# A change to a kernel

A Trainium2 kernel in raw Bass. Each change is traced through the code before it is run; then its result is given, and at the end why.

## The inputs

From the reference program:

~~~python
kernel_name = 'mk_xattn_ffn_d1_seqx_r8_5c8827'
~~~

The reference program's inputs, by name, type and shape:

~~~text
x: float32 [1, 1024, 128]
ctx_1024: float32 [1, 6404, 128]
L0_xattn_w_cq: float32 [128]
L0_xattn_b_cq: float32 []
L0_xattn_w_c: float32 [128]
L0_xattn_b_c: float32 []
L0_xattn_w_q: float32 [128]
L0_xattn_b_q: float32 []
L0_xattn_W_l: float32 [128, 512]
L0_xattn_b_l: float32 [128]
L0_ffn_wr: float32 [128, 8]
L0_ffn_br: float32 [8]
L0_ffn_w1: float32 [8, 128, 512]
L0_ffn_b1: float32 [8, 512]
L0_ffn_w2: float32 [8, 512, 128]
L0_ffn_b2: float32 [8, 128]
~~~

## The kernel

This version passes the check below. Parts that the changes do not touch are left out, as marked.

~~~python
import concourse.bass as bass
from concourse import mybir
from contextlib import ExitStack
import math
F32 = mybir.dt.float32
F16 = mybir.dt.float16
I32 = mybir.dt.int32
ACT = mybir.ActivationFunctionType
ALU = mybir.AluOpType
AX = mybir.AxisListType
P = 128
def build(nc, x, ctxT, ctx, w_cq, w_c, w_q, b3, wlT, b_l, wr, br, w1, b1, w2, b2, out):
    N, D = x.shape
    Q = ctx.shape[0]
    E, _, F = w1.shape
    T = N // P
    QT = -(-Q // P)
    QF = Q // P
    QTAIL = Q - QF * P
    QP = QT * P
    FC = F // P
    CH = 512
    NCH = -(-Q // CH)
    GR = 2 * CH
    NG = -(-Q // GR)
    TW = GR // P
    TAILP = QP - (NG - 1) * GR
    GS = 16.0
    LIFT = 14 * math.log(2.0)
    EPS = 1e-5
    WC = E * F // (T // 2)
    NB = T + E - 1
    ROUTE_CONSTS = 17
    ROW = 2 * D + 1
    NOWHERE = 1 << 20
    RING = 3
    XRE = E * F + (F + D) + (F + D) // 2
    LAG = 4
    def cols(k, size):
        return k * size, min((k + 1) * size, Q)
    def tiles(e):
        return range(e * TW, min((e + 1) * TW, QT))
    es = ExitStack()
    with es:
        def sb(name, shape, dt=F32):
            return es.enter_context(nc.sbuf_tensor(name, shape, dt))
        def sem(name):
            return es.enter_context(nc.semaphore(name))
        c_sb = sb("c_sb", [P, T, D])
        cT = sb("cT", [P, N])
        gh = sb("gh", [P, N], F16)
        gl = sb("gl", [P, N], F16)
        stageT = sb("stageT", [P, Q])
        w1p = sb("w1p", [P, 2, E * F], F16)
# ... lines 55 to 58 left out
        S = sb("S", [P, Q])
# ... lines 60 to 62 left out
        PT = sb("PT", [P, 2 * QT, P], F16)
        a_sb = sb("a_sb", [P, N])
        g32 = a_sb
        idf = sb("idf", [P, P])
        ones = sb("ones", [P, P])
# ... lines 68 to 78 left out
        otmp = sb("otmp", [P, D])
        vecs = sb("vecs", [P, 4])
        vecs16 = sb("vecs16", [P, 2])
        b3s = sb("b3s", [3, 1])
        b3r = sb("b3r", [3, T])
# ... lines 84 to 103 left out
        before = sb("before", [P, P], F16)
# ... lines 105 to 115 left out
        def carve(n, dt=F32):
            at[0] += n
            return S[:, at[0] - n:at[0]].bitcast(dt) if dt != F32 else S[:, at[0] - n:at[0]]
# ... lines 119 to 137 left out
        yt = stageT[:, RING * D:2 * RING * D].rearrange("p (r d) -> p r d", d=D)
        x_sb = Pf[:, 0, :].rearrange("p (t d) -> p t d", d=D)
        b12f = stageT[0:40, E * F:E * F + F + D]
        b12t = stageT[0:40, E * F + F + D:E * F + F + D + (F + D) // 2].bitcast(F16)
        psS = [es.enter_context(nc.psum_tensor(f"psS{i}", [P, GR], F32)) for i in range(3)]
        psX = es.enter_context(nc.psum_tensor("psX", [P, CH], F32))
        psO = es.enter_context(nc.psum_tensor("psO", [P, CH], F32))
        psA = [psO, psX]
        x_landed = sem("x_landed")
        x_re_landed = sem("x_re_landed")
        x_re_ready = sem("x_re_ready")
        small_landed = sem("small_landed")
        qT_landed = [sem(f"qT_landed{n}") for n in range(NG)]
        qn_landed = [sem(f"qn_landed{n}") for n in range(NG)]
        qtail_landed = sem("qtail_landed")
        late_landed = sem("late_landed")
        w1_landed = sem("w1_landed")
        w2_landed = [sem(f"w2_landed{k}") for k in range(T // 2)]
        out_landed = sem("out_landed")
        consts_ready = sem("consts_ready")
        tail_zeroed = sem("tail_zeroed")
        var_ready = sem("var_ready")
        sqrt_ready = sem("sqrt_ready")
        c_ready = sem("c_ready")
        cT_in_psum = sem("cT_in_psum")
        g_ready = sem("g_ready")
        cT_ready = sem("cT_ready")
        qTh_ready = sem("qTh_ready")
        qTl_ready = sem("qTl_ready")
        qTl_pool_ready = sem("qTl_pool_ready")
        qnh_ready = sem("qnh_ready")
        qn_ready = sem("qn_ready")
        scores_in_psum = sem("scores_in_psum")
        scores_out = sem("scores_out")
        max_parts = sem("max_parts")
        negb_ready = sem("negb_ready")
        exp_done = sem("exp_done")
        pT_landed = [sem(f"pT_landed{e}") for e in range(NG)]
        high_done = sem("high_done")
        low_done = sem("low_done")
        low_pool_done = sem("low_pool_done")
        pv_done = sem("pv_done")
        o_small = sem("o_small")
        o_out = sem("o_out")
        row_term_in_psum = sem("row_term_in_psum")
        row_term_ready = sem("row_term_ready")
        m1_ready = sem("m1_ready")
        m1T_in_psum = sem("m1T_in_psum")
        m2_ready = sem("m2_ready")
        top_in_psum = sem("top_in_psum")
        nM_ready = sem("nM_ready")
        eb_ready = sem("eb_ready")
        q2c_in_psum = sem("q2c_in_psum")
        wc2_ready = sem("wc2_ready")
# ... lines 192 to 200 left out
        dve_chain = sem("dve_chain")
# ... lines 202 to 213 left out
        rest_landed = sem("rest_landed")
        xT_in_psum = sem("xT_in_psum")
        xT_high = sem("xT_high")
        xT_low = sem("xT_low")
        h_in_psum = sem("h_in_psum")
        gelu_done = sem("gelu_done")
        h_high = sem("h_high")
        h_low = sem("h_low")
        y_in_psum = sem("y_in_psum")
        y_part = sem("y_part")
        y_ready = sem("y_ready")
        y_landed = [sem(f"y_landed{i}") for i in range(RING)]
        xs = nc.dram_tensor("rows_by_expert", [NB * P, ROW], F32).ap()
        block = es.enter_context(nc.Block())
        psH = [psS[i][:, 0:CH] for i in range(RING)]
        psY = [psS[i][:, CH:CH + 2 * D] for i in range(RING)]
        psXT = [psX, psO, psX]
        H = T // 2
        GROUPS = ((0, H), (H, T - 1), (T - 1, T))
        TURNS = ((0, H), (H, T - 2), (T - 2, T - 1), (T - 1, T))
        aT_psum = [psS[2][:, 0:CH], psS[2][:, CH:GR], psS[2][:, CH:GR], psO[:, 0:P]]
        z_psum = [psS[0][:, 0:CH], psS[1][:, 0:CH], psO[:, P:P + D]]
        x2T_psum = [psS[2][:, 0:CH], psS[2][:, CH:GR]]
        cT_psum = [psO, psX]
        router_psum = psS[0][:, CH:CH + T * E]
        rank_psum, count_psum = psS[0][:, 0:T * E], psS[1][:, 0:E]
        POOL_LOW = (3, 5)
        DVE_LOW = [n for n in range(NG) if n not in POOL_LOW]
        def ctx_rows(n):
            j0, j1 = n * 8, min(n * 8 + 8, QT)
            return stageN[:, j0 * D:j1 * D].rearrange("p (j d) -> p j d", d=D), j0, j1
        LOW_POOL = (3,)
        LOW_DVE = [e for e in range(NG) if e not in LOW_POOL]
        def wait_low(eng, t, e):
            if isinstance(t, int) and t == T - 1:
                eng.wait_ge(low_done, t * len(LOW_DVE) + e + 1)
            elif e in LOW_POOL:
                eng.wait_ge(low_pool_done, t * len(LOW_POOL) + LOW_POOL.index(e) + 1)
            else:
                eng.wait_ge(low_done, t * len(LOW_DVE) + LOW_DVE.index(e) + 1)
        def piece(e):
            n, w = len(tiles(e)), cols(e, GR)[1] - e * GR
            buf = Phl[:, e % 3, :, :] if e < NG - 1 else Ptail[:, :, :]
            return (buf.rearrange("p a w -> p (a w)"), buf[:, 0, 0:w], buf[:, 1, 0:w],
                    PT[:, 2 * e * TW:2 * e * TW + 2 * n, :])
        @block.sync
        def _(sp):
            sp.dma_start(x_sb[:, :, :], x.rearrange("(t p) d -> p t d", p=P)).then_inc(x_landed, 16)
            for n in range(NG):
                a, b = cols(n, GR)
                sp.dma_start(stageT[:, a:b], ctxT[:, a:b]).then_inc(qT_landed[n], 16)
            for n in range(NG):
                j0, j1 = n * 8, min(n * 8 + 8, QF)
# ... lines 267 to 271 left out
            sp.wait_ge(qTl_ready, len(DVE_LOW))
            sp.wait_ge(qTl_pool_ready, len(POOL_LOW))
            sp.dma_start(stageT[:, 0:E * F].rearrange("p (e f) -> p e f", f=F),
                         w1.rearrange("e h f -> h e f")).then_inc(w1_landed, 16)
# ... lines 276 to 279 left out
            def transpose(t, e, has_prev):
                wait_low(sp, t, e)
                if has_prev:
                    sp.wait_ge(pv_done, (t - 1) * NG + e + 1)
                else:
                    sp.wait_ge(qn_ready, e + 1)
                src, _, _, dst = piece(e)
                sp.dma_start_transpose(dst, src).then_inc(pT_landed[e], 16)
# ... lines 288 to 304 left out
            with sp.Fori(0, NB // RING - 1) as k:
                for i in range(RING):
                    sp.wait_ge(xT_in_psum, k * RING + i + 1)
                    sp.dma_start(xblk[:, i, :],
                                 xs[bass.ds((k * RING + RING + i) * P, P), 0:D]).then_inc(x_blk_landed[i], 16)
        NSMALL = 6
        NLATE = 2
        @block.gpsimd
        def _(pool):
            nc.gpsimd.memset(idf[:, :], 0.0).then_inc(consts_ready, 1)
            nc.gpsimd.memset(ones[:, :], 1.0).then_inc(consts_ready, 1)
            pool.wait_ge(consts_ready, 2)
            nc.gpsimd.affine_select(out=idf[:, :], in_=idf[:, :], compare_op=ALU.not_equal, fill=1.0, base=0,
                                    pattern=[[-1, P]], channel_multiplier=1).then_inc(consts_ready, 1)
            nc.gpsimd.memset(stageN[:, QF * D:QT * D], 0.0).then_inc(tail_zeroed, 1)
            nc.gpsimd.memset(Ptail[:, :, :], 0.0).then_inc(consts_ready, 1)
            for n in POOL_LOW:
                a, b = cols(n, GR)
                pool.wait_ge(qTh_ready, n + 1)
                nc.gpsimd.tensor_tensor(qTl[:, a:b], stageT[:, a:b], qTh[:, a:b],
                                        ALU.subtract).then_inc(qTl_pool_ready, 1)
            for n in range(NG):
                pool.wait_ge(qnh_ready, n + 1)
                src, j0, j1 = ctx_rows(n)
                nc.gpsimd.tensor_tensor(qn[:, j0:j1, 1, :], src, qn[:, j0:j1, 0, :],
                                        ALU.subtract).then_inc(qn_ready, 1)
            step = [0]
            def then(ins):
                step[0] += 1
                ins.then_inc(route_consts, 1)
                pool.wait_ge(route_consts, step[0])
            def numbers(dst, n, pattern, base=0):
                then(nc.gpsimd.iota(ints[:, 0:n], pattern=pattern, base=base, channel_multiplier=0))
                then(nc.gpsimd.tensor_copy(dst, ints[:, 0:n]))
            numbers(iota_e[:, :], E, [[1, E]])
            numbers(kedge[:, :, :].rearrange("p e k -> p (e k)"), E * T, [[0, E], [P, T]])
            numbers(slot_no[:, :, :].rearrange("p b e -> p (b e)"), NB * E, [[P, NB], [0, E]])
            then(nc.gpsimd.memset(tri[:, :, :], float(P)))
            then(nc.gpsimd.affine_select(out=tri[:, :, :], in_=tri[:, :, :], compare_op=ALU.is_gt, fill=0.0, base=0,
                                         pattern=[[1, E], [-1, E]], channel_multiplier=0))
            then(nc.gpsimd.memset(ones16[:, :], 1.0))
            then(nc.gpsimd.affine_select(out=before[:, :], in_=ones16[:, :], compare_op=ALU.is_gt, fill=0.0, base=0,
                                         pattern=[[1, P]], channel_multiplier=-1))
            then(nc.gpsimd.iota(token[:, :], pattern=[[P, T]], base=0, channel_multiplier=1))
            def low_piece(t, e):
                pool.wait_ge(high_done, t * NG + e + 1)
                _, hi, lo, _ = piece(e)
                nc.gpsimd.tensor_tensor(lo, Pf[:, e % 3, 0:hi.shape[1]], hi, ALU.subtract).then_inc(low_pool_done, 1)
            for e in LOW_POOL:
                low_piece(0, e)
            pool.wait_ge(b12_landed, 64)
            then(nc.gpsimd.memset(b12[:, :], 0.0))
            then(nc.gpsimd.tensor_copy(b12[0:E, :], b12f[0:E, :]))
            then(nc.gpsimd.tensor_copy(b12t[32:32 + E, :], b12f[32:32 + E, :]))
            nc.gpsimd.tensor_tensor(b12[32:32 + E, :], b12f[32:32 + E, :], b12t[32:32 + E, :],
                                    ALU.subtract).then_inc(b12_ready, 1)
            pool.wait_ge(b12_ready, 1)
            nc.gpsimd.memset(empty[:, :], 0.0).then_inc(empty_ready, 1)
            pool.wait_ge(empty_ready, 1)
            nc.gpsimd.iota(empty[:, 2 * D:ROW].bitcast(I32), pattern=[[0, 1]], base=NOWHERE,
                           channel_multiplier=0).then_inc(empty_ready, 1)
            then(nc.gpsimd.memset(pick[:, :, :], 0.0))
            for r in (0, 32):
                then(nc.gpsimd.affine_select(out=pick[:, :, :], in_=pick[:, :, :], compare_op=ALU.not_equal, fill=1.0,
                                             base=-r, pattern=[[-1, E], [0, P]], channel_multiplier=1))
            def split(n, parts, landed):
                k = n if parts is w1p else n - H
                at = k * WC if isinstance(n, int) else pool.snap(k * WC, min_val=0, max_val=E * F - WC)
                src = stageT[:, bass.ds(at, WC)]
                pool.wait_ge(landed, 16)
                nc.gpsimd.tensor_copy(parts[:, 0, bass.ds(at, WC)], src).then_inc(w_high, 1)
                pool.wait_ge(w_high, n + 1)
                nc.gpsimd.tensor_tensor(parts[:, 1, bass.ds(at, WC)], src,
                                        parts[:, 0, bass.ds(at, WC)], ALU.subtract).then_inc(w_low, 1)
            def beside(t, parts, landed):
                for e in LOW_POOL:
                    low_piece(t, e)
                split(t - 1, parts, landed)
            for e in LOW_POOL:
                low_piece(1, e)
            pool.wait_ge(x_re_landed, 16)
            pool.wait_ge(small_landed, 16 * NSMALL)
            nc.gpsimd.tensor_tensor(x_re, x_re, blr[:, :].unsqueeze(1).broadcast_to([P, T, D]),
                                    ALU.add).then_inc(x_re_ready, 1)
            split(0, w1p, w1_landed)
            with pool.Fori(2, H + 1) as t:
                beside(t, w1p, w1_landed)
            for t in range(H + 1, T - 1):
                beside(t, w2p, w2_landed[t - 1 - H])
            for n in range(T - 2, T):
                split(n, w2p, w2_landed[n - H])
            pool.wait_ge(x2n_ready, T)
            nc.gpsimd.tensor_copy(pay[:, :, 2 * D:ROW].bitcast(I32), token[:, :].unsqueeze(2)).then_inc(tokens_ready, 1)
            pool.wait_ge(tokens_ready, 1)
            pool.wait_ge(slots_emptied, 16 * (NB // RING))
            pool.wait_ge(pos_ready, 1)
            for t in range(T):
                pool.indirect_dma_start(out=xs, out_offset=bass.IndirectOffsetOnAxis(ap=pos[:, t:t + 1], axis=0),
                                        in_=pay[:, t, :], in_offset=None).then_inc(rows_sent, 16)
            for b in range(NB):
                i = b % RING
                pool.wait_ge(y_ready, b + 1)
                pool.indirect_dma_start(out=out, out_offset=bass.IndirectOffsetOnAxis(ap=ids[:, i:i + 1], axis=0),
                                        in_=yf[:, i, :], in_offset=None, bounds_check=N - 1,
                                        oob_is_err=False).then_inc(y_landed[i], 16)
            for i in range(RING):
                pool.wait_ge(y_landed[i], 16 * (NB // RING))
        @block.scalar
        def _(act):
            for i, v in enumerate((w_cq, w_q, w_c)):
                act.dma_start(vecs[:, i:i + 1], v.rearrange("(p o) -> p o", o=1)).then_inc(small_landed, 16)
            act.dma_start(b3s[:, :], b3.rearrange("(p o) -> p o", o=1)).then_inc(small_landed, 16)
            act.dma_start(blr[:, :], b_l.rearrange("(o d) -> o d", o=1).broadcast_to([P, D])).then_inc(small_landed, 16)
            act.dma_start(brs[:, :], br.rearrange("(o d) -> o d", o=1).broadcast_to([P, E])).then_inc(small_landed, 16)
            act.dma_start(wrs[:, :], wr).then_inc(late_landed, 16)
            def deviation(n, t0, t1):
                act.wait_ge(var_ready, n)
                nc.scalar.activation(sc1[:, t0:t1], sc2[:, t0:t1], ACT.Sqrt).then_inc(sqrt_ready, 1)
            deviation(1, 0, T)
            for n in range(NG):
                a, b = cols(n, GR)
                act.wait_ge(qT_landed[n], 16)
                nc.scalar.copy(qTh[:, a:b], stageT[:, a:b]).then_inc(qTh_ready, 1)
            for n in range(NG):
                act.wait_ge(qn_landed[n], 16)
                if n == NG - 1:
                    act.wait_ge(qtail_landed, 16)
                src, j0, j1 = ctx_rows(n)
                nc.scalar.copy(qn[:, j0:j1, 0, :], src).then_inc(qnh_ready, 1)
            def exp_piece(t, e):
                a, b = cols(e, GR)
                if e == 0:
                    act.wait_ge(negb_ready, t + 1)
                if e >= 3:
                    wait_low(act, t, e - 3)
                elif not isinstance(t, int):
                    wait_low(act, t - 1, (NG - 1, 4, 5)[e])
                nc.scalar.activation(Pf[:, e % 3, 0:b - a], S[:, a:b], ACT.Exp, bias=negb[:, bass.ds(t, 1)],
                                     accum_out=Lp[:, bass.ds(t * NG + e, 1)]).then_inc(exp_done, 1)
            def high(t, e, has_prev):
                act.wait_ge(exp_done, t * NG + e + 1)
                if e == NG - 1 and has_prev:
                    act.wait_ge(pT_landed[e], 16 * t)
                elif e == NG - 1:
                    act.wait_ge(consts_ready, 4)
                elif e >= 3:
                    act.wait_ge(pT_landed[e - 3], 16 * (t + 1))
                elif has_prev:
                    act.wait_ge(pT_landed[e + 3], 16 * t)
                _, hi, _, _ = piece(e)
                nc.scalar.copy(hi, Pf[:, e % 3, 0:hi.shape[1]]).then_inc(high_done, 1)
            def step(t, has_prev):
                for e in range(NG):
                    exp_piece(t, e)
                    high(t, e, has_prev)
            step(0, False)
            with act.Fori(1, T - 1) as t:
                step(t, True)
            for e in range(NG):
                exp_piece(T - 1, e)
                high(T - 1, e, True)
                if e == 2:
                    act.wait_ge(nM_ready, 1)
                    nc.scalar.activation(eb[:, :], Mrow[:, :], ACT.Exp, bias=nM[:, :],
                                         accum_out=es1[:, :]).then_inc(eb_ready, 1)
            act.wait_ge(eb_ready, 1)
            nc.scalar.activation(warm[:, 0:1], es1[:, :], ACT.Sqrt)
            deviation(2, 0, H)
            deviation(3, H, T)
            nc.scalar.activation(warm[:, 1:2], es1[:, :], ACT.Gelu)
            def x_high(b, i):
                act.wait_ge(xT_in_psum, b + 1)
                if not isinstance(b, int) or b >= RING:
                    act.wait_ge(h_in_psum, b - RING + 1)
                nc.scalar.copy(xTp[:, i, 0, :], psXT[i][:, 0:P]).then_inc(xT_high, 1)
            def hidden(b, i):
                act.wait_ge(h_in_psum, b + 1)
                if not isinstance(b, int) or b >= RING:
                    act.wait_ge(h_low, b - RING + 1)
                    act.wait_ge(y_in_psum, b - RING + 1)
                nc.scalar.activation(hf[:, i, :], psH[i], ACT.Gelu).then_inc(gelu_done, 1)
                act.wait_ge(gelu_done, b + 1)
                nc.scalar.copy(hp[:, i, 0, :], hf[:, i, :]).then_inc(h_high, 1)
            for i in range(RING):
                x_high(i, i)
            hidden(0, 0)
            hidden(1, 1)
            with act.Fori(0, NB // RING - 1) as k:
                for i in range(RING):
                    x_high(k * RING + RING + i, i)
# ... lines 495 to 497 left out
        def _(dve):
            chain = [0]
            def link(ins):
                chain[0] += 1
                ins.then_inc(dve_chain, 1)
                dve.wait_ge(dve_chain, chain[0])
            norms = [0]
            def statistics(src, t0, t1):
                for t in range(t0, t1):
                    last = nc.vector.bn_stats(out=st[:, t, :], in_=src[:, t, :])
                link(last)
                for t in range(t0, t1):
                    last = nc.vector.bn_aggr(out=mv[:, t, :], in_=st[:, t, :])
                link(last)
            def normalise(src, dst, t0, t1, done):
                r = slice(t0, t1)
                nc.vector.tensor_scalar(sc2[:, r], mv[:, r, 1], EPS, None, ALU.add).then_inc(var_ready, 1)
                norms[0] += 1
                dve.wait_ge(sqrt_ready, norms[0])
                link(nc.vector.reciprocal(rstd[:, r], sc1[:, r]))
                link(nc.vector.tensor_tensor(sc1[:, r], rstd[:, r], rstd[:, r], ALU.mult))
                link(nc.vector.tensor_tensor(sc1[:, r], sc1[:, r], sc2[:, r], ALU.mult))
                link(nc.vector.tensor_scalar(sc1[:, r], sc1[:, r], -0.5, 1.5, ALU.mult, ALU.add))
                link(nc.vector.tensor_tensor(rstd[:, r], rstd[:, r], sc1[:, r], ALU.mult))
                for t in range(t0, t1):
                    nc.vector.tensor_scalar(dst[:, t, :], src[:, t, :], mv[:, t, 0:1], rstd[:, t:t + 1],
                                            ALU.subtract, ALU.mult).then_inc(done, 1)
            dve.wait_ge(x_landed, 16)
            statistics(x_sb, 0, T)
            normalise(x_sb, c_sb, 0, T, c_ready)
            dve.wait_ge(small_landed, 16 * NSMALL)
            link(nc.vector.tensor_scalar(vecs16[:, :], vecs[:, 0:2], GS, None, ALU.mult))
            nc.vector.tensor_copy(b3r[:, :], b3s[:, :].broadcast_to([3, T])).then_inc(g_ready, 1)
            def features(h):
                a, b = h * CH, (h + 1) * CH
                dve.wait_ge(cT_in_psum, h + 1)
                link(nc.vector.tensor_scalar(g32[:, a:b], cT_psum[h][:, :], vecs16[:, 0:1], vecs16[:, 1:2],
                                             ALU.mult, ALU.add))
                link(nc.vector.tensor_copy(gh[:, a:b], g32[:, a:b]))
                nc.vector.tensor_tensor(gl[:, a:b], g32[:, a:b], gh[:, a:b], ALU.subtract).then_inc(g_ready, 1)
            def features_c(h):
                nc.vector.tensor_copy(cT[:, h * CH:(h + 1) * CH], cT_psum[h][:, :]).then_inc(cT_ready, 1)
            features(0)
            def low_qT(n):
                a, b = cols(n, GR)
                dve.wait_ge(qTh_ready, n + 1)
                nc.vector.tensor_tensor(qTl[:, a:b], stageT[:, a:b], qTh[:, a:b],
                                        ALU.subtract).then_inc(qTl_ready, 1)
            def scores(u, n, has_prev):
                a, b = cols(n, GR)
                dve.wait_ge(scores_in_psum, u * NG + n + 1)
                if has_prev:
                    dve.wait_ge(exp_done, (u - 1) * NG + n + 1)
                    if n == 0:
                        dve.wait_ge(negb_ready, u)
                nc.vector.tensor_scalar(out=S[:, a:b], in0=psS[n % 3][:, 0:b - a], scalar1=1.0 / GS, scalar2=None,
                                        op0=ALU.mult, op1=ALU.max,
                                        accum_out=mxp[:, n:n + 1]).then_inc(scores_out, 1)
            def row_max(u):
                dve.wait_ge(scores_out, (u + 1) * NG)
                nc.vector.tensor_reduce(out=mx[:, bass.ds(u, 1)], in_=mxp[:, :], axis=AX.X,
                                        op=ALU.max).then_inc(max_parts, 1)
                dve.wait_ge(max_parts, u + 1)
                nc.vector.tensor_scalar(negb[:, bass.ds(u, 1)], mx[:, bass.ds(u, 1)], -1.0, LIFT,
                                        ALU.mult, ALU.add).then_inc(negb_ready, 1)
            def low(t, e):
                if e in LOW_POOL and not (isinstance(t, int) and t == T - 1):
                    return
                dve.wait_ge(high_done, t * NG + e + 1)
                _, hi, lo, _ = piece(e)
                nc.vector.tensor_tensor(lo, Pf[:, e % 3, 0:hi.shape[1]], hi, ALU.subtract).then_inc(low_done, 1)
            def attended(t, odd):
                nc.vector.tensor_reduce(out=Ls[:, :], in_=Lp[:, bass.ds(t * NG, NG)], axis=AX.X,
                                        op=ALU.add).then_inc(o_small, 1)
                dve.wait_ge(o_small, 3 * t + 1)
                nc.vector.reciprocal(Li[:, :], Ls[:, :]).then_inc(o_small, 1)
                dve.wait_ge(o_small, 3 * t + 2)
                dve.wait_ge(pv_done, (t + 1) * NG)
                nc.vector.tensor_scalar(otmp[:, :], psA[odd][:, 0:D], Li[:, :], None, ALU.mult).then_inc(o_small, 1)
                dve.wait_ge(o_small, 3 * t + 3)
                nc.vector.scalar_tensor_tensor(out=a_sb[:, bass.ts(t, D)], in0=psA[odd][:, D:2 * D], scalar=Li[:, :],
                                               in1=otmp[:, :], op0=ALU.mult, op1=ALU.add).then_inc(o_out, 1)
            def step(t, odd, has_prev, has_next):
                for e in range(NG):
                    if e == LAG and has_prev:
                        attended(t - 1, 1 - odd)
                    if has_next:
                        scores(t + 1, e, True)
                    low(t, e)
                if has_next:
                    row_max(t + 1)
            for n in range(NG):
                if n in DVE_LOW:
                    low_qT(n)
                if n >= 1:
                    scores(0, n - 1, False)
            scores(0, NG - 1, False)
            row_max(0)
            features_c(0)
            features_c(1)
            features(1)
            step(0, 0, False, True)
            dve.wait_ge(row_term_in_psum, 1)
            nc.vector.tensor_copy(row_term[:, :], psX[:, 0:T]).then_inc(row_term_ready, 1)
            with dve.Fori(1, T - 2, 2) as t:
                step(t, 1, True, True)
                step(t + 1, 0, True, True)
            def transposed(g):
                t0, t1 = TURNS[g]
                a, b = t0 * P, t1 * P
                dve.wait_ge(scores_in_psum, T * NG)
                dve.wait_ge(aT_in_psum, g + 1)
                link(nc.vector.tensor_copy(aT[:, a:b], aT_psum[g][:, 0:b - a]))
                nc.vector.tensor_tensor(caT[:, a:b], aT[:, a:b], cT[:, a:b], ALU.mult).then_inc(caT_ready, 1)
            def residual(g):
                dve.wait_ge(x_re_ready, 1)
                t0, t1 = GROUPS[g]
                dve.wait_ge(z_in_psum, g + 1)
                dve.wait_ge(scores_in_psum, T * NG)
                link(nc.vector.tensor_tensor(x1[:, t0:t1, :],
                                             z_psum[g][:, 0:(t1 - t0) * D].rearrange("p (t d) -> p t d", d=D),
                                             x_re[:, t0:t1, :], ALU.add))
            def router_operand(h):
                dve.wait_ge(x2T_in_psum, h + 1)
                nc.vector.tensor_copy(x2T[:, h * H * P:(h + 1) * H * P], x2T_psum[h][:, :]).then_inc(x2T_ready, 1)
            dve.wait_ge(max_parts, T)
            dve.wait_ge(row_term_ready, 1)
            link(nc.vector.tensor_tensor(Mrow[:, :], mx[:, :], row_term[:, :], ALU.add))
            nc.vector.tensor_reduce(out=m1[:, :], in_=Mrow[:, :], axis=AX.X, op=ALU.max).then_inc(m1_ready, 1)
            low(T - 1, 0)
# ... lines 628 to 631 left out
            dve.wait_ge(top_in_psum, 1)
            nc.vector.tensor_scalar(nM[:, :], psS[0][:, CH:CH + 1], -1.0, None, ALU.mult).then_inc(nM_ready, 1)
            transposed(1)
            low(T - 1, 2)
# ... lines 636 to 638 left out
            dve.wait_ge(q2c_in_psum, 1)
            link(nc.vector.reciprocal(Bi[:, :], psS[1][:, CH:CH + 1]))
            link(nc.vector.tensor_tensor(q2c[:, :], psS[0][:, CH:CH + 1], Bi[:, :], ALU.mult))
            dve.wait_ge(late_landed, 16 * NLATE)
            nc.vector.scalar_tensor_tensor(out=wc2[:, :], in0=wl[:, 3, :], scalar=q2c[:, :], in1=wl[:, 0, :],
                                           op0=ALU.mult, op1=ALU.add).then_inc(wc2_ready, 1)
            low(T - 1, 5)
            transposed(2)
# ... lines 647 to 660 left out
            link(nc.vector.tensor_tensor(rsc[:, :, :], router_psum.rearrange("p (t e) -> p t e", e=E),
                                         brs[:, :].unsqueeze(1).broadcast_to([P, T, E]), ALU.add))
            link(nc.vector.tensor_reduce(out=rmx[:, :], in_=rsc[:, :, :], axis=AX.X, op=ALU.max))
            link(nc.vector.tensor_tensor(cand[:, :, :], rsc[:, :, :],
# ... lines 665 to 667 left out
            link(nc.vector.scalar_tensor_tensor(out=cand[:, :, :], in0=cand[:, :, :], scalar=float(E), in1=iob,
                                                op0=ALU.mult, op1=ALU.add))
            link(nc.vector.tensor_reduce(out=rmx[:, :], in_=cand[:, :, :], axis=AX.X, op=ALU.min))
            nc.vector.tensor_tensor(oneh[:, :, :], iob, rmx[:, :].unsqueeze(2).broadcast_to([P, T, E]),
                                    ALU.is_equal).then_inc(chosen_ready, 1)
            dve.wait_ge(ranks_in_psum, 1)
            link(nc.vector.tensor_tensor(more[:, :, :], count_psum.unsqueeze(2).broadcast_to([P, E, T]),
                                         kedge[:, :, :], ALU.is_gt))
            link(nc.vector.tensor_reduce(out=nblk[:, :], in_=more[:, :, :], axis=AX.X, op=ALU.add))
            link(nc.vector.tensor_tensor(more[:, :, :], tri[:, :, :],
                                         nblk[:, :].unsqueeze(1).broadcast_to([P, E, E]), ALU.mult))
            link(nc.vector.tensor_reduce(out=sblk[:, :], in_=more[:, :, :], axis=AX.X, op=ALU.add))
            link(nc.vector.tensor_tensor(rank[:, :, :], rank_psum.rearrange("p (t e) -> p t e", e=E),
                                         sblk[:, :].unsqueeze(1).broadcast_to([P, T, E]), ALU.add))
            link(nc.vector.tensor_tensor(rank[:, :, :], rank[:, :, :], oneh[:, :, :], ALU.mult))
            link(nc.vector.tensor_reduce(out=posf[:, :], in_=rank[:, :, :], axis=AX.X, op=ALU.add))
            nc.vector.tensor_copy(pos[:, :], posf[:, :]).then_inc(pos_ready, 1)
            link(nc.vector.scalar_tensor_tensor(out=eblk[:, :], in0=nblk[:, :], scalar=float(P), in1=sblk[:, :],
                                                op0=ALU.mult, op1=ALU.add))
            link(nc.vector.tensor_tensor(past[:, :, :], eblk[:, :].unsqueeze(1).broadcast_to([P, NB, E]),
                                         slot_no[:, :, :], ALU.is_le))
            link(nc.vector.tensor_reduce(out=bexpf[:, :], in_=past[:, :, :], axis=AX.X, op=ALU.add))
            nc.vector.tensor_scalar(bexp[:, :], bexpf[:, :], float(E - 1), None, ALU.min).then_inc(experts_ready, 1)
            def x_low(b, i):
                dve.wait_ge(xT_high, b + 1)
                nc.vector.tensor_tensor(xTp[:, i, 1, :], psXT[i][:, 0:P], xTp[:, i, 0, :],
                                        ALU.subtract).then_inc(xT_low, 1)
            def hidden_low(b, i):
                dve.wait_ge(h_high, b + 1)
                nc.vector.tensor_tensor(hp[:, i, 1, :], hf[:, i, :], hp[:, i, 0, :], ALU.subtract).then_inc(h_low, 1)
            def finish(b, i):
                dve.wait_ge(y_in_psum, b + 1)
                nc.vector.tensor_tensor(yt[:, i, :], psY[i][:, 0:D], rest[:, bass.ds(b, 1), 0:D], ALU.add)\
                    .then_inc(y_part, 1)
                dve.wait_ge(y_part, b + 1)
                nc.vector.tensor_copy(ids[:, i:i + 1], rest[:, bass.ds(b, 1), D:D + 1].bitcast(I32))
                nc.vector.tensor_tensor(yf[:, i, :], psY[i][:, D:2 * D], yt[:, i, :], ALU.add).then_inc(y_ready, 1)
            for i in range(RING):
                x_low(i, i)
# ... lines 707 to 724 left out
        def _(pe):
            pe.wait_ge(consts_ready, 3)
            for t in range(T):
                pe.wait_ge(c_ready, t + 1)
                last = nc.tensor.transpose(cT_psum[t // 4][:, (t % 4) * P:(t % 4 + 1) * P], c_sb[:, t, :], idf[:, :])
                if t % 4 == 3:
                    last.then_inc(cT_in_psum, 1)
            def scores(u, c, has_prev):
                a, b = cols(c, CH)
                n = c // 2
                if c % 2 == 0:
                    if n >= 3:
                        pe.wait_ge(scores_out, u * NG + n - 2)
                    elif has_prev and n == 0:
                        pe.wait_ge(scores_out, u * NG)
                dst = psS[n % 3][:, (c % 2) * CH:(c % 2) * CH + b - a]
                g_h, g_l = gh[:, bass.ts(u, P)], gl[:, bass.ts(u, P)]
                nc.tensor.matmul(dst, g_h, qTh[:, a:b], start=True, stop=False)
                nc.tensor.matmul(dst, g_h, qTl[:, a:b], start=False, stop=False)
                last = nc.tensor.matmul(dst, g_l, qTh[:, a:b], start=False, stop=True)
                if c % 2 == 1 or c == NCH - 1:
                    last.then_inc(scores_in_psum, 1)
            def weighted(t, odd, e, has_prev):
                pe.wait_ge(pT_landed[e], 16 * (t + 1))
                if not has_prev:
                    pe.wait_ge(qn_ready, e + 1)
                if has_prev and e == 0 and (not isinstance(t, int) or t > 1):
                    pe.wait_ge(o_out, t - 1)
                n = len(tiles(e))
                for i, j in enumerate(tiles(e)):
                    nc.tensor.matmul(psA[odd][:, 0:2 * D], PT[:, 2 * e * TW + i, :],
                                     qn[:, j, :, :].rearrange("p a d -> p (a d)"),
                                     start=(j == 0), stop=False, skip_group_check=True)
                    last = nc.tensor.matmul(psA[odd][:, 0:D], PT[:, 2 * e * TW + n + i, :], qn[:, j, 0, :],
                                            start=False, stop=(j == QT - 1), skip_group_check=True)
                last.then_inc(pv_done, 1)
            def row_terms():
                pe.wait_ge(cT_ready, 2)
                pe.wait_ge(g_ready, 3)
                nc.tensor.matmul(psX[:, 0:T], ones[0:3, :], b3r[:, :], start=True, stop=False, skip_group_check=True)
                for t in range(T):
                    last = nc.tensor.matmul(psX[:, t:t + 1], cT[:, t * P:(t + 1) * P], vecs[:, 2:3],
                                            start=False, stop=(t == T - 1), skip_group_check=True)
                last.then_inc(row_term_in_psum, 1)
            def step(t, odd, has_prev, has_next):
                for e in range(NG):
                    if not has_prev and e == LAG:
                        row_terms()
                    if has_next:
                        for c in range(2 * e, min(2 * e + 2, NCH)):
                            scores(t + 1, c, True)
                    if e >= LAG:
                        weighted(t, odd, e - LAG, has_prev)
                    elif has_prev:
                        weighted(t - 1, 1 - odd, NG - LAG + e, True)
            pe.wait_ge(g_ready, 2)
            for c in range(NCH):
                if c % 2 == 0 and c // 2 in DVE_LOW:
                    pe.wait_ge(qTl_ready, DVE_LOW.index(c // 2) + 1)
                elif c % 2 == 0:
                    pe.wait_ge(qTl_pool_ready, POOL_LOW.index(c // 2) + 1)
                scores(0, c, False)
            step(0, 0, False, True)
            pe.wait_ge(qn_ready, NG)
            pe.wait_ge(row_term_ready, 1)
            with pe.Fori(1, T - 2, 2) as t:
                step(t, 1, True, True)
                step(t + 1, 0, True, True)
            def turn_a(g):
                t0, t1 = TURNS[g]
                pe.wait_ge(o_out, t1)
                if g == 2:
                    pe.wait_ge(caT_ready, 2)
                for t in range(t0, t1):
                    last = nc.tensor.transpose(aT_psum[g][:, (t - t0) * P:(t - t0 + 1) * P],
                                               a_sb[:, t * D:(t + 1) * D], idf[:, :])
                last.then_inc(aT_in_psum, 1)
            def linear_a(g):
                t0, t1 = TURNS[g]
                pe.wait_ge(caT_ready, g + 1)
                if g < 2:
                    pe.wait_ge(nM_ready, 1)
                pe.wait_ge(late_landed, 16 * NLATE)
                for t in range(t0, t1):
                    k = t // H if t < T - 1 else 2
                    dst = z_psum[k][:, (t - GROUPS[k][0]) * D:(t - GROUPS[k][0] + 1) * D]
                    r = slice(t * P, (t + 1) * P)
                    nc.tensor.matmul(dst, aT[:, r], wl[:, 1, :], start=(t == GROUPS[k][0]), stop=False,
                                     skip_group_check=True)
                    nc.tensor.matmul(dst, caT[:, r], wl[:, 2, :], start=False, stop=False, skip_group_check=True)
            def linear_c(g):
                t0, t1 = GROUPS[g]
                pe.wait_ge(wc2_ready, 1)
                for t in range(t0, t1):
                    last = nc.tensor.matmul(z_psum[g][:, (t - t0) * D:(t - t0 + 1) * D], cT[:, t * P:(t + 1) * P],
                                            wc2[:, :], start=False, stop=(t == t1 - 1), skip_group_check=True)
                last.then_inc(z_in_psum, 1)
            def turn_x2(h):
                pe.wait_ge(x2n_ready, (h + 1) * H)
                for t in range(h * H, (h + 1) * H):
                    last = nc.tensor.transpose(x2T_psum[h][:, (t - h * H) * P:(t - h * H + 1) * P], x2n[:, t, :],
                                               idf[:, :])
                last.then_inc(x2T_in_psum, 1)
            def router(h):
                pe.wait_ge(x2T_ready, h + 1)
                for t in range(h * H, (h + 1) * H):
                    last = nc.tensor.matmul(router_psum[:, t * E:(t + 1) * E], x2T[:, t * P:(t + 1) * P], wrs[:, :],
                                            start=True, stop=True)
                if h == 1:
                    last.then_inc(router_in_psum, 1)
# ... lines 835 to 840 left out
            pe.wait_ge(m2_ready, 1)
            nc.tensor.matmul(psS[0][:, CH:CH + 1], ones[0:1, :], m2[:, :], start=True, stop=True)\
                .then_inc(top_in_psum, 1)
            weighted(T - 2, 0, 4, True)
# ... lines 845 to 849 left out
            for t in range(T):
                nc.tensor.matmul(psS[0][:, CH:CH + 1], c_sb[:, t, :], eb[:, t:t + 1], start=(t == 0), stop=(t == T - 1))
            nc.tensor.matmul(psS[1][:, CH:CH + 1], ones[:, :], es1[:, :], start=True, stop=True)\
                .then_inc(q2c_in_psum, 1)
            weighted(T - 1, 1, 0, True)
# ... lines 855 to 880 left out
            def turn(lap, i):
                pe.wait_ge(x_blk_landed[i], 16 * (lap + 1))
                b = lap * RING + i
                ago = (1, 3, 2)[i]
                if not isinstance(b, int) or b >= ago:
                    pe.wait_ge(xT_low, b - ago + 1)
                nc.tensor.transpose(psXT[i][:, 0:P], xblk[:, i, :], idf[:, :]).then_inc(xT_in_psum, 1)
            expert_reg = [pe.alloc_register(f"expert{j}") for j in range(RING + 2)]
            def experts(b, n):
                pe.reg_load(expert_reg[0:n], bexp[0:1, bass.ds(b, n)])
                return [pe.snap(r, min_val=0, max_val=E - 1) for r in expert_reg[0:n]]
# ... lines 892 to 942 left out
def kernel(**inputs):
# ... lines 944 to 967 left out
    args = [nc.dram_tensor(k, v.shape, _mybir.dt.from_np(v.dtype), kind="ExternalInput").ap()
            for k, v in arrays.items()]
    args.append(nc.dram_tensor("out_x", arrays["in_x"].shape, _mybir.dt.float32, kind="ExternalOutput").ap())
    build(nc, *args)
    r = _run(nc, [arrays], core_ids=[0])
    return r.results[0]["out_x"][None]
~~~

## The check

Each version is built for the chip and then run in the instruction-level simulator with its race detector on. The run must end, and the outputs must be finite and agree with the reference within bounds. A version can fail by a data race, a semaphore race, a deadlock, NaN or inf, wrong values, a read of memory that it has not written, or a refusal by the build. The simulator fills memory that was never written with NaN and refuses most reads of bytes that still belong to an earlier tile.

## Change 1, to the kernel above

~~~diff
--- before.py
+++ after.py
@@ -161,7 +161,11 @@
         c_ready = sem("c_ready")
         cT_in_psum = sem("cT_in_psum")
         g_ready = sem("g_ready")
+        vecs16_ready = sem("vecs16_ready")
         cT_ready = sem("cT_ready")
+        late_g_ready = sem("late_g_ready")
+        late_gh_ready = sem("late_gh_ready")
+        late_gl_ready = sem("late_gl_ready")
         qTh_ready = sem("qTh_ready")
         qTl_ready = sem("qTl_ready")
         qTl_pool_ready = sem("qTl_pool_ready")
@@ -237,7 +241,7 @@
         cT_psum = [psO, psX]
         router_psum = psS[0][:, CH:CH + T * E]
         rank_psum, count_psum = psS[0][:, 0:T * E], psS[1][:, 0:E]
-        POOL_LOW = (3, 5)
+        POOL_LOW = (0, 2, 5)
         DVE_LOW = [n for n in range(NG) if n not in POOL_LOW]
         def ctx_rows(n):
             j0, j1 = n * 8, min(n * 8 + 8, QT)
@@ -328,6 +332,8 @@
                 src, j0, j1 = ctx_rows(n)
                 nc.gpsimd.tensor_tensor(qn[:, j0:j1, 1, :], src, qn[:, j0:j1, 0, :],
                                         ALU.subtract).then_inc(qn_ready, 1)
+            pool.wait_ge(late_gh_ready, 1)
+            nc.gpsimd.tensor_tensor(gl[:, CH:N], g32[:, CH:N], gh[:, CH:N], ALU.subtract).then_inc(late_gl_ready, 1)
             step = [0]
             def then(ins):
                 step[0] += 1
@@ -431,6 +437,15 @@
                     act.wait_ge(qtail_landed, 16)
                 src, j0, j1 = ctx_rows(n)
                 nc.scalar.copy(qn[:, j0:j1, 0, :], src).then_inc(qnh_ready, 1)
+            act.wait_ge(cT_in_psum, 2)
+            act.wait_ge(g_ready, 2)
+            for h in range(2):
+                nc.scalar.copy(cT[:, h * CH:(h + 1) * CH], cT_psum[h][:, :]).then_inc(cT_ready, 1)
+            act.wait_ge(vecs16_ready, 1)
+            nc.scalar.activation(g32[:, CH:N], cT_psum[1][:, :], ACT.Identity, bias=vecs16[:, 1:2],
+                                 scale=vecs16[:, 0:1]).then_inc(late_g_ready, 1)
+            act.wait_ge(late_g_ready, 1)
+            nc.scalar.copy(gh[:, CH:N], g32[:, CH:N]).then_inc(late_gh_ready, 1)
             def exp_piece(t, e):
                 a, b = cols(e, GR)
                 if e == 0:
@@ -526,18 +541,14 @@
             statistics(x_sb, 0, T)
             normalise(x_sb, c_sb, 0, T, c_ready)
             dve.wait_ge(small_landed, 16 * NSMALL)
-            link(nc.vector.tensor_scalar(vecs16[:, :], vecs[:, 0:2], GS, None, ALU.mult))
+            nc.vector.tensor_scalar(vecs16[:, :], vecs[:, 0:2], GS, None, ALU.mult).then_inc(vecs16_ready, 1)
+            dve.wait_ge(vecs16_ready, 1)
             nc.vector.tensor_copy(b3r[:, :], b3s[:, :].broadcast_to([3, T])).then_inc(g_ready, 1)
-            def features(h):
-                a, b = h * CH, (h + 1) * CH
-                dve.wait_ge(cT_in_psum, h + 1)
-                link(nc.vector.tensor_scalar(g32[:, a:b], cT_psum[h][:, :], vecs16[:, 0:1], vecs16[:, 1:2],
-                                             ALU.mult, ALU.add))
-                link(nc.vector.tensor_copy(gh[:, a:b], g32[:, a:b]))
-                nc.vector.tensor_tensor(gl[:, a:b], g32[:, a:b], gh[:, a:b], ALU.subtract).then_inc(g_ready, 1)
-            def features_c(h):
-                nc.vector.tensor_copy(cT[:, h * CH:(h + 1) * CH], cT_psum[h][:, :]).then_inc(cT_ready, 1)
-            features(0)
+            dve.wait_ge(cT_in_psum, 1)
+            link(nc.vector.tensor_scalar(g32[:, 0:CH], cT_psum[0][:, :], vecs16[:, 0:1], vecs16[:, 1:2],
+                                         ALU.mult, ALU.add))
+            link(nc.vector.tensor_copy(gh[:, 0:CH], g32[:, 0:CH]))
+            nc.vector.tensor_tensor(gl[:, 0:CH], g32[:, 0:CH], gh[:, 0:CH], ALU.subtract).then_inc(g_ready, 1)
             def low_qT(n):
                 a, b = cols(n, GR)
                 dve.wait_ge(qTh_ready, n + 1)
@@ -593,9 +604,6 @@
                     scores(0, n - 1, False)
             scores(0, NG - 1, False)
             row_max(0)
-            features_c(0)
-            features_c(1)
-            features(1)
             step(0, 0, False, True)
             dve.wait_ge(row_term_in_psum, 1)
             nc.vector.tensor_copy(row_term[:, :], psX[:, 0:T]).then_inc(row_term_ready, 1)
@@ -760,7 +768,7 @@
                 last.then_inc(pv_done, 1)
             def row_terms():
                 pe.wait_ge(cT_ready, 2)
-                pe.wait_ge(g_ready, 3)
+                pe.wait_ge(late_g_ready, 1)
                 nc.tensor.matmul(psX[:, 0:T], ones[0:3, :], b3r[:, :], start=True, stop=False, skip_group_check=True)
                 for t in range(T):
                     last = nc.tensor.matmul(psX[:, t:t + 1], cT[:, t * P:(t + 1) * P], vecs[:, 2:3],
@@ -787,6 +795,7 @@
             step(0, 0, False, True)
             pe.wait_ge(qn_ready, NG)
             pe.wait_ge(row_term_ready, 1)
+            pe.wait_ge(late_gl_ready, 1)
             with pe.Fori(1, T - 2, 2) as t:
                 step(t, 1, True, True)
                 step(t + 1, 0, True, True)
~~~

### Trace

1. Hunks in order.
 - New semaphores `vecs16_ready`, `late_g_ready`, `late_gh_ready`, `late_gl_ready`.
 - `POOL_LOW` becomes (0, 2, 5); `DVE_LOW` is derived from it; `qTl` pieces change owner.
 - GpSimd gains `gl[:, CH:N] = g32 - gh` after the `qn` loop.
 - ScalarE gains two copies PSUM to `cT`, an Identity into `g32[:, CH:N]`, and a copy into `gh[:, CH:N]`, all before the first exp.
 - VectorE: the `vecs16` increment moves from `dve_chain` to `vecs16_ready`; `features(0)` is inlined; `features_c(0)`, `features_c(1)` and `features(1)` go.
 - TensorE: `row_terms` waits `late_g_ready` in place of `g_ready` 3; a `late_gl_ready` wait is added before the loop.

2. Sizes. `cT_psum[t // 4]` has two entries and `x_sb` is a `[P, T, D]` view of one `Pf` slot, so T = 8, D = 128, N = 1024, CH = 512. `(NG - 1, 4, 5)[e]` names the last user of `Pf` slots 0, 1, 2, which fits NG = 7. `DVE_LOW` was [0, 1, 2, 4, 6] and becomes [1, 3, 4, 6].

3. Counts for `qTl`. GpSimd runs n = 0, 2, 5, each after `pool.wait_ge(qTh_ready, n + 1)`, raising `qTl_pool_ready` to 1, 2, 3. VectorE runs n = 1, 3, 4, 6, raising `qTl_ready` to 1..4. TensorE looks up `DVE_LOW.index(c // 2) + 1` or `POOL_LOW.index(c // 2) + 1`: c = 0 waits pool 1, c = 2 dve 1, c = 4 pool 2, c = 6 dve 2, c = 10 pool 3, c = 12 dve 4. SP waits `len(DVE_LOW)` = 4 and `len(POOL_LOW)` = 3 before w1 overwrites `stageT`. Each semaphore has one incrementing engine, so no increment can stand in for another.

4. Can the startup order lock? VectorE at n = 0 does nothing; at n = 1 it does `low_qT(1)`, then `scores(0, 0)`, which needs `scores_in_psum` 1, hence piece 0 from GpSimd. GpSimd's three pieces wait only on `qTh_ready`, raised by ScalarE from `qT_landed`. At n = 3 TensorE needs `scores_out` 1 and `qTl_ready` 2; VectorE gives the second after `scores(0, 1)`, which needs only TensorE's n = 1. At n = 5 pool 3 needs no score, and n = 6 needs `low_qT(6)`, issued after `scores(0, 4)`. No cycle.

5. `vecs16`. VectorE writes it with `.then_inc(vecs16_ready, 1)` and at once does `dve.wait_ge(vecs16_ready, 1)`, so its own scalar-pointer read is covered; the Trainium skill's VectorE page says that such a same-engine read needs a wait. ScalarE waits the same value before using `vecs16` as scale and bias. `link` counts itself through `chain[0]`, so dropping one link shifts no value.

6. `g_ready`. It now totals 2: `b3r`, then first-half `gl`. TensorE and ScalarE both wait 2, meaning both increments. `row_terms` read `b3r` and `vecs` under `g_ready` 3 before; the earlier `pe.wait_ge(g_ready, 2)` on the same queue covers them, VectorE having waited `small_landed`. That closes the removed wait.

7. Could ScalarE collide in PSUM? `cT_psum[0]` is psO and `cT_psum[1]` is psX, one bank each. ScalarE waits `cT_in_psum` 2, so all eight transposes are complete. VectorE's only remaining read is of psO, followed by link waits and the `gl` write that brings `g_ready` to 2; ScalarE waits for that before touching psO. Bank clashes with VectorE or TensorE are excluded here. The scores running meanwhile use psS.

8. When does TensorE next write those banks? In `step(0, 0, False, True)` at e = 4, `row_terms()` comes before `weighted(0, 0, 0, False)`. It waits `cT_ready` 2 (both copies read) and `late_g_ready` 1 (the Identity read psX). The psX write follows both, and the psO write of `weighted` follows on the same queue. e = 0..3 only call `scores(1, c)`, writing psS. Neither bank is written early.

9. The Identity computes `func(scale * in + bias)` with scale `vecs16[:, 0:1]` and bias `vecs16[:, 1:2]`, the VectorE mult-add. The skill's ScalarE page allows per-partition pointer scale and bias and a PSUM input, rounding once; that is far below the fp16 split. Output is fp32 in SBUF. ScalarE then waits `late_g_ready` 1 before reading `g32` for `gh`.

10. GpSimd's subtraction reads SBUF fp32 and fp16 and writes fp16, the same type mix as its `qTl` work, no PSUM. It waits `late_gh_ready` 1; ScalarE issued that copy only after the `g32` write completed, so both inputs are ordered.

11. Suspicion: does TensorE read late `gh`/`gl` too soon? `scores(u)` uses columns u*128. `scores(0)` and `scores(1)` use 0..255, first half. In `Fori(1, T - 2, 2)`, t = 1 gives u = 2 and 3; t = 3 gives u = 4 and 5, the first to touch column 512; t = 5 gives u = 6 and 7. `pe.wait_ge(late_gl_ready, 1)` stands before the loop and implies `gh` as well. Closed by that line.

12. `g32 = a_sb`: could an output overwrite `g32[:, CH:N]` while GpSimd reads? `attended(t)` writes columns t*128, so t = 4 is first; `attended(4)` waits `pv_done` 35, produced by TensorE inside the loop, after `late_gl_ready`. `attended(0..3)` lands in 0..511, read only by VectorE itself, up to the `gl` write that brings `g_ready` to 2; TensorE waits for that before it raises the `pv_done` that `attended` waits for. Safe.

13. `cT` changes writer. TensorE's readers follow `cT_ready` 2 in `row_terms`. VectorE's reader in `transposed` waits `scores_in_psum` T*NG, raised by TensorE after that wait; `row_term_in_psum` also orders it. Closed.

14. Deadlock in the new middle. ScalarE stops at `cT_in_psum` 2, `g_ready` 2 and `vecs16_ready`; these need TensorE's first transposes and VectorE's opening, whose needs (`sqrt_ready` 1, ScalarE's small DMAs) precede on ScalarE's queue. GpSimd's wait on `late_gh_ready` comes after its `qn` loop; ScalarE finishes the `qnh` copies first and needs nothing of GpSimd's later work. ScalarE's e = 6 exp needs GpSimd's `low_piece(0, 3)`, reached after `gl` and the constants. TensorE's `late_gl_ready` wait follows from the same chain. No cycle.

15. Left out: part of the SP loads, the layout of `qTl` and `stageN`, and any hidden wait on these names. The new semaphores add four; the printed ones stay well under 256.

16. Weighing: no fault appears. The riskiest new access is ScalarE's late read of psX against `row_terms`, closed by `pe.wait_ge(late_g_ready, 1)`; next is the aliased `g32`, closed by the `late_gl_ready` wait. The forecast is a pass, with the unseen lines as the residual doubt.

Verdict before the run: it passes the check (chance of passing: 90 in 100).

### Result

The version passed the check.

## Why change 1 passed

A near version failed with a data race:

~~~text
PsumBankConflict: PSUM bank conflict (core 0): Activation READ(psO) and the earlier DVE READ(psO) both use PSUM bank 7, partitions 0-31, and nothing orders them: the earlier instruction is DVE instruction #33 and engine Activation is only synchronized with DVE instructions through #30.
[cut]
~~~

From that version to this one:

~~~diff
--- before.py
+++ after.py
@@ -439,4 +439,5 @@
                 nc.scalar.copy(qn[:, j0:j1, 0, :], src).then_inc(qnh_ready, 1)
             act.wait_ge(cT_in_psum, 2)
+            act.wait_ge(g_ready, 2)
             for h in range(2):
                 nc.scalar.copy(cT[:, h * CH:(h + 1) * CH], cT_psum[h][:, :]).then_inc(cT_ready, 1)
~~~

The easiest break was bank sharing. ScalarE's new `nc.scalar.copy(cT[:, h * CH:(h + 1) * CH], cT_psum[h][:, :])` reads psO, which VectorE also reads into `g32[:, 0:CH]`. Two readers of one bank on different engines, here on the same partitions, are a conflict when nothing orders them: the message says so, and the Trainium skill's PSUM page reports that a ScalarE read colliding with a VectorE read raises `PSUM_COLLISION`.

`act.wait_ge(cT_in_psum, 2)` orders ScalarE only after TensorE's transposes. `act.wait_ge(g_ready, 2)` does the rest: the second increment sits on the first-half `gl` write, which VectorE issues only after link waits on the psO read.

The near version lacks that line. Counting VectorE's program, T = 8 gives 16 statistics instructions, 6 small ones and 8 normalisations: 30. Those reach ScalarE through `c_ready` and TensorE. `vecs16` and `b3r` follow, so #33 is likely the `g32` read, counting from 1. The message's "#33" and "through #30" fit.

Before the change `features` and `features_c` both ran on VectorE, so no second engine read these banks there. TensorE's later writes stay behind `cT_ready` 2 and `late_g_ready` 1. Whether the unordered reads would overlap on a chip is not run.

The trace in hindsight. The forecast was right. Step 7 decided it: it named the psO read on VectorE and closed it with `g_ready` 2, the line the near version lacks. Recounted: the `qTl` waits of step 3, `pv_done` 35 = 5 × 7 in step 12, and column 4 × 128 = 512 in step 11 all hold. Step 2 inferred T and D from an index and a view and NG from the tuple `(NG - 1, 4, 5)`, and the message's #30 agrees with T = 8. Step 15's doubt about left-out SP loads and layouts is settled for the simulator only.

To carry over. When a PSUM read moves to another engine, check that it waits for the old engine's remaining reads of the same bank, not only for the matmul or transpose that filled it; two reads collide too.
